# Split-precision (hi/lo float32r) attention output projection, with new buffer sharing and handshakes

A Trainium2 kernel in raw Bass, reviewed for correctness before it was run.

## The reference

~~~python
import numpy as np
import jax
import jax.numpy as jnp
def _softmax(x, axis=-1):
    return jax.nn.softmax(x, axis=axis)
def _gelu(x):
    return jax.nn.gelu(x, approximate=True)
def _silu(x):
    return jax.nn.silu(x)
def _sigmoid(x):
    return jax.nn.sigmoid(x)
def _layernorm(x, axis=-1, eps=1e-05):
    m = jnp.mean(x, axis=axis, keepdims=True)
    v = jnp.var(x, axis=axis, keepdims=True)
    return (x - m) / jnp.sqrt(v + eps)
def _scatter_add(tgt, idx, src, axis=0):
    return tgt.at[idx].add(src)
def _segment_sum(src, seg, n):
    return jax.ops.segment_sum(src, seg, n)
kernel_name = 'mk_vit_tower_cls_d1_tok_img1024_r4_9b5d0f'
def setup_inputs(seed: int=0):
    np.random.seed(seed)
    _w = jnp.asarray
    def _rec_inputs():
        import jax
        import jax.numpy as jnp
        _rk = jax.random.key(seed)
        x = -0.000222058 + 0.999998 * jax.random.normal(jax.random.fold_in(_rk, 1), (32, 3, 64, 64), jnp.float32)
        cls_tok = 0.02 * jax.random.normal(jax.random.fold_in(_rk, 5), (1, 1, 256), jnp.float32)
        return (x, cls_tok)
    x, cls_tok = _rec_inputs()
    def _L0_tok_setup():
        import jax, jax.numpy as jnp
        import numpy as np
        IMG, PS, C, OUT = (64, 16, 3, 256)
        NP = IMG // PS
        IN_FEAT = C * PS * PS
        key = jax.random.key(seed)
        k1, k2, k3, k4 = jax.random.split(key, 4)
        x = jax.random.normal(k1, (128, C, IMG, IMG), dtype=jnp.float32)
        W = jax.random.normal(k2, (OUT, IN_FEAT), dtype=jnp.float32) / np.sqrt(IN_FEAT)
        b = jax.random.normal(k3, (OUT,), dtype=jnp.float32) * 0.01
        pos_emb = jax.random.normal(k4, (NP * NP, OUT), dtype=jnp.float32)
        return {'x': x, 'W': W, 'b': b, 'pos_emb': pos_emb}
    _L0_tok_all = _L0_tok_setup()
    _L0_tok_in = {k: v for k, v in _L0_tok_all.items() if k in ('W', 'b', 'pos_emb')}
    del _L0_tok_all
    def _L0_attn_setup():
        import jax, jax.numpy as jnp
        import numpy as np
        import math
        N_HEAD = 16
        N_KV_HEAD = 4
        HEAD_DIM = 64
        ROPE_THETA = 10000.0
        def _rope_cache(T, D, dtype):
            inv_freq = 1.0 / ROPE_THETA ** (jnp.arange(0, D, 2, dtype=dtype) / D)
            t = jnp.arange(T, dtype=dtype)
            freqs = jnp.einsum('i,j->ij', t, inv_freq)
            return (jnp.cos(freqs)[None, None], jnp.sin(freqs)[None, None])
        def _apply_rope(x, cos, sin):
            x1 = x[..., ::2]
            x2 = x[..., 1::2]
            return jnp.concatenate([x1 * cos - x2 * sin, x1 * sin + x2 * cos], axis=-1)
        key = jax.random.key(seed)
        k0, k1, k2, k3, k4 = jax.random.split(key, 5)
        B, T, C = (4, 512, 256)
        scale = 0.02
        return {'x': jax.random.normal(k0, (B, T, C), dtype=jnp.float32), 'Wq': jax.random.normal(k1, (C, N_HEAD * HEAD_DIM), dtype=jnp.float32) * scale, 'Wk': jax.random.normal(k2, (C, N_KV_HEAD * HEAD_DIM), dtype=jnp.float32) * scale, 'Wv': jax.random.normal(k3, (C, N_KV_HEAD * HEAD_DIM), dtype=jnp.float32) * scale, 'Wo': jax.random.normal(k4, (N_HEAD * HEAD_DIM, C), dtype=jnp.float32) * scale}
    _L0_attn_all = _L0_attn_setup()
    _L0_attn_in = {k: v for k, v in _L0_attn_all.items() if k in ('Wq', 'Wk', 'Wv', 'Wo')}
    del _L0_attn_all
    def _L0_ffn_setup():
        import jax, jax.numpy as jnp
        import numpy as np
        HIDDEN = 256
        INNER = 1024
        def _weight_quant(w):
            scale = 1.0 / jnp.clip(jnp.mean(jnp.abs(w)), 1e-05)
            wq = jnp.clip(jnp.round(w * scale), -1.0, 1.0) / scale
            return w + jax.lax.stop_gradient(wq - w)
        def _act_quant(x):
            scale = 127.0 / jnp.clip(jnp.max(jnp.abs(x), axis=-1, keepdims=True), 1e-05)
            xq = jnp.clip(jnp.round(x * scale), -128.0, 127.0) / scale
            return x + jax.lax.stop_gradient(xq - x)
        def _bitlinear(x, w):
            return jnp.einsum('bsi,oi->bso', _act_quant(x), _weight_quant(w))
        key = jax.random.key(seed)
        k0, k1, k2, k3 = jax.random.split(key, 4)
        x = jax.random.normal(k0, (4, 512, HIDDEN), dtype=jnp.float32)
        w_gate = jax.random.normal(k1, (INNER, HIDDEN), dtype=jnp.float32) / np.sqrt(HIDDEN)
        w_up = jax.random.normal(k2, (INNER, HIDDEN), dtype=jnp.float32) / np.sqrt(HIDDEN)
        w_down = jax.random.normal(k3, (HIDDEN, INNER), dtype=jnp.float32) / np.sqrt(INNER)
        return {'x': x, 'w_gate': w_gate, 'w_up': w_up, 'w_down': w_down}
    _L0_ffn_all = _L0_ffn_setup()
    _L0_ffn_in = {k: v for k, v in _L0_ffn_all.items() if k in ('w_gate', 'w_up', 'w_down')}
    del _L0_ffn_all
    return {'x': x, 'cls_tok': cls_tok, 'L0_tok_W': _L0_tok_in['W'], 'L0_tok_b': _L0_tok_in['b'], 'L0_tok_pos_emb': _L0_tok_in['pos_emb'], 'L0_attn_Wq': _L0_attn_in['Wq'], 'L0_attn_Wk': _L0_attn_in['Wk'], 'L0_attn_Wv': _L0_attn_in['Wv'], 'L0_attn_Wo': _L0_attn_in['Wo'], 'L0_ffn_w_gate': _L0_ffn_in['w_gate'], 'L0_ffn_w_up': _L0_ffn_in['w_up'], 'L0_ffn_w_down': _L0_ffn_in['w_down']}
def reference(x, cls_tok, L0_tok_W, L0_tok_b, L0_tok_pos_emb, L0_attn_Wq, L0_attn_Wk, L0_attn_Wv, L0_attn_Wo, L0_ffn_w_gate, L0_ffn_w_up, L0_ffn_w_down):
    import jax
    import jax.numpy as jnp
    def _L0_tok_ref(x, W, b, pos_emb):
        import jax, jax.numpy as jnp
        import numpy as np
        IMG, PS, C, OUT = (64, 16, 3, 256)
        NP = IMG // PS
        IN_FEAT = C * PS * PS
        B = x.shape[0]
        p = x.reshape(B, C, NP, PS, NP, PS).transpose(0, 1, 2, 4, 3, 5)
        p = p.transpose(0, 2, 3, 1, 4, 5)
        p = p.reshape(B, NP * NP, IN_FEAT)
        out = jnp.einsum('bnf,of->bno', p, W) + b + pos_emb
        return out
    def _L0_attn_ref(x, Wq, Wk, Wv, Wo):
        import jax, jax.numpy as jnp
        import numpy as np
        import math
        N_HEAD = 16
        N_KV_HEAD = 4
        HEAD_DIM = 64
        ROPE_THETA = 10000.0
        def _rope_cache(T, D, dtype):
            inv_freq = 1.0 / ROPE_THETA ** (jnp.arange(0, D, 2, dtype=dtype) / D)
            t = jnp.arange(T, dtype=dtype)
            freqs = jnp.einsum('i,j->ij', t, inv_freq)
            return (jnp.cos(freqs)[None, None], jnp.sin(freqs)[None, None])
        def _apply_rope(x, cos, sin):
            x1 = x[..., ::2]
            x2 = x[..., 1::2]
            return jnp.concatenate([x1 * cos - x2 * sin, x1 * sin + x2 * cos], axis=-1)
        B, T, C = x.shape
        H, Hkv, D = (N_HEAD, N_KV_HEAD, HEAD_DIM)
        q = (x @ Wq).reshape(B, T, H, D).transpose(0, 2, 1, 3)
        k = (x @ Wk).reshape(B, T, Hkv, D).transpose(0, 2, 1, 3)
        v = (x @ Wv).reshape(B, T, Hkv, D).transpose(0, 2, 1, 3)
        rep = H // Hkv
        k = jnp.repeat(k, rep, axis=1)
        v = jnp.repeat(v, rep, axis=1)
        cos, sin = _rope_cache(T, D, x.dtype)
        q = _apply_rope(q, cos, sin)
        k = _apply_rope(k, cos, sin)
        att = jnp.einsum('bhtd,bhsd->bhts', q, k) / math.sqrt(D)
        mask = jnp.tril(jnp.ones((T, T), dtype=bool))
        att = jnp.where(mask, att, -jnp.inf)
        att = jax.nn.softmax(att, axis=-1)
        y = jnp.einsum('bhts,bhsd->bhtd', att, v)
        y = y.transpose(0, 2, 1, 3).reshape(B, T, H * D)
        return y @ Wo
    def _L0_ffn_ref(x, w_gate, w_up, w_down):
        import jax, jax.numpy as jnp
        import numpy as np
        HIDDEN = 256
        INNER = 1024
        def _weight_quant(w):
            scale = 1.0 / jnp.clip(jnp.mean(jnp.abs(w)), 1e-05)
            wq = jnp.clip(jnp.round(w * scale), -1.0, 1.0) / scale
            return w + jax.lax.stop_gradient(wq - w)
        def _act_quant(x):
            scale = 127.0 / jnp.clip(jnp.max(jnp.abs(x), axis=-1, keepdims=True), 1e-05)
            xq = jnp.clip(jnp.round(x * scale), -128.0, 127.0) / scale
            return x + jax.lax.stop_gradient(xq - x)
        def _bitlinear(x, w):
            return jnp.einsum('bsi,oi->bso', _act_quant(x), _weight_quant(w))
        gate = jax.nn.silu(_bitlinear(x, w_gate))
        up = _bitlinear(x, w_up)
        return _bitlinear(gate * up, w_down)
    h = _L0_tok_ref(x, L0_tok_W, L0_tok_b, L0_tok_pos_emb)
    h = jnp.concatenate([jnp.broadcast_to(cls_tok, (h.shape[0], 1, h.shape[2])), h], axis=1)
    h = h + _L0_attn_ref(_layernorm(h, axis=-1), L0_attn_Wq, L0_attn_Wk, L0_attn_Wv, L0_attn_Wo)
    h = h + _L0_ffn_ref(_layernorm(h, axis=-1), L0_ffn_w_gate, L0_ffn_w_up, L0_ffn_w_down)
    return h
_drawn_inputs = setup_inputs
def setup_inputs(seed=0):
    import zlib
    import numpy as np
    out = dict(_drawn_inputs(seed))
    spreads = {}
    factors = {'L0_tok_b': 7.421, 'L0_attn_Wq': 8.0, 'L0_attn_Wk': 8.0}
    for name, (base, spread) in spreads.items():
        noise = np.random.default_rng([zlib.crc32(name.encode()), seed]).standard_normal(out[name].shape)
        drawn = base * np.exp(spread * noise) if base else spread * noise
        out[name] = jnp.asarray(drawn.astype(out[name].dtype))
    for name, factor in factors.items():
        out[name] = (out[name] * factor).astype(out[name].dtype)
    return out
~~~

## The kernel before

This version passed the check below.

Parts that the change does not touch are left out, as marked.

~~~python
from contextlib import ExitStack
import concourse.bass as bass
from concourse import mybir
ALU = mybir.AluOpType
ACT = mybir.ActivationFunctionType
F32 = mybir.dt.float32
F32R = mybir.dt.float32r
BF16 = mybir.dt.bfloat16
AX_X = mybir.AxisListType.X
P = 128
B = 32
N = 16
S = N + 1
C = 256
CC = C // P
IN_FEAT = 768
FC = IN_FEAT // P
G, R, D = 4, 4, 64
HD = D // 2
INNER = 1024
IC = INNER // P
TOK = B * N
TILES = TOK // P
TI = P // N
PAIRS = TI // 2
HALF = TOK // 2
GK = G * S
EPS = 1e-5
MASKED = -1e30
MAGIC = 1.5 * 2.0 ** 23
QMAX = 127.0
SCALE = float(D) ** -0.5
XQ_BANK = (3, 0, 0, 0, 0)
DOWN_BANK = (7, 7, 1, 7, 1)
ORDER = (0, 1, 2, 3, 4)
BY_TILE = 3
WARM = 9
def build(nc, xT, w_tok, tok_b, pos, cls_tok, wq, wk, wv, wo, w_gate, w_up, w_down,
          cos_t, sin_t, mask_t, eye_f, out):
    with ExitStack() as ctx:
        def sb(name, shape, dt=F32):
            return ctx.enter_context(nc.sbuf_tensor(name, shape, dt))
        def sem(name):
            return ctx.enter_context(nc.semaphore(name))
        def share(*uses):
            sets, largest = [], 0
            for use in uses:
                with ExitStack() as until:
                    sets.append([until.enter_context(nc.sbuf_tensor(*t)) for t in use])
# ... lines 50 to 55 left out
                largest = max(largest, size)
            sb("room_of_" + uses[0][0][0], [P, largest // 4])
            return sets
        (x_sb, wtok_sb), (wq_hi, wq_lo), (sg, g2) = share(
            [("x_sb", [P, FC, TOK], F32), ("wtok_sb", [P, FC, C], F32)],
            [("wq_hi", [P, CC, R, 2, P], F32), ("wq_lo", [P, CC, R, 2, P], F32)],
            [("sg", [P, 2, INNER], F32), ("g2", [P, 2, INNER], F32)])
        (wv_hi, wv_lo, wk_hi, wk_lo), (sc, ex) = share(
            [("wv_hi", [P, CC, C], F32), ("wv_lo", [P, CC, C], F32),
             ("wk_hi", [P, CC, 2, P], F32), ("wk_lo", [P, CC, 2, P], F32)],
            [("sc", [P, TILES, PAIRS * GK], F32), ("ex", [P, TILES, PAIRS * GK], F32)])
        (yT_lo,), (g2T,) = share([("yT_lo", [P, CC, TOK], F32)], [("g2T", [P, 2, IC, P], BF16)])
        b_sb = sb("b_sb", [P, C])
        pos_sb = sb("pos_sb", [P, C])
        posb = sb("posb", [P, C])
        wq_sb = sb("wq_sb", [P, CC, R, 2, P])
        wk_sb = sb("wk_sb", [P, CC, 2, P])
        wv_sb = sb("wv_sb", [P, CC, C])
        wo_sb = sb("wo_sb", [P, 2, R, C])
        wo_sum = sb("wo_sum", [P, 2, C])
        raw = {n: sb(f"raw_{n}", [P, 2 * INNER]) for n in ("gate", "up", "down")}
        tern = {n: sb(f"tern_{n}", [P, 2 * INNER], BF16) for n in ("gate", "up", "down")}
        cos_sb = sb("cos_sb", [P, N])
        sin_sb = sb("sin_sb", [P, N])
        mask_sb = sb("mask_sb", [P, S])
        eyef = sb("eyef", [P, P])
        eyeb = sb("eyeb", [P, P], BF16)
        ones = sb("ones", [P, P])
        mhalf = sb("mhalf", [P, 1])
        magic = sb("magic", [P, 2])
        h_sb = sb("h_sb", [P, TILES + 1, C])
        y_sb = sb("y_sb", [P, 2, C])
        yT_hi = sb("yT_hi", [P, CC, TOK])
        yT_cls = sb("yT_cls", [P, CC, 1])
        stats = sb("stats", [P, TILES + 1, 2, 8])
        rstd = sb("rstd", [P, TILES + 1, 2, 2])
        rc = sb("rc", [P, 2, 2, HALF])
        rs = sb("rs", [P, 2, 2, HALF])
        kr = sb("kr", [P, 2, HALF])
        qr = sb("qr", [P, 2, B, R, N])
        kb = sb("kb", [P, 2, B, GK])
        kcls = sb("kcls", [P, 2])
        v_sb = sb("v_sb", [P, TILES + 1, C])
        vb = sb("vb", [GK, B, C])
# ... lines 100 to 103 left out
        pT = sb("pT", [GK, 2, PAIRS * P])
        oT = sb("oT", [P, 2, 2, R, P])
        asum = sb("asum", [P, 4])
        wm = sb("wm", [P, 3])
# ... lines 108 to 115 left out
        g2m = rc[:, :, :, :].rearrange("p a j n -> p (a j n)")
        g2q = sb("g2q", [P, 2, INNER], BF16)
        o_sb = h_sb
        v_dram = nc.dram_tensor("v_scratch", [TOK + 1, C], F32, kind="Internal").ap()
        bank = [ctx.enter_context(nc.psum_tensor(f"bank{i}", [P, 512], F32)) for i in range(8)]
# ... lines 121 to 123 left out
        ld_x = [sem(f"ld_x{c}") for c in range(FC)]
        ld_wk, ld_wv, ld_wo, ld_gate, ld_up, ld_down = (sem(n) for n in (
            "ld_wk", "ld_wv", "ld_wo", "ld_gate", "ld_up", "ld_down"))
        ld_wq = [sem(f"ld_wq{c}") for c in range(2)]
        v_stored = sem("v_stored")
# ... lines 129 to 135 left out
        yT_psum, yT_ready, yT_lo_ready = sem("yT_psum"), sem("yT_ready"), sem("yT_lo_ready")
        w_hi_ready, w_lo_ready = sem("w_hi_ready"), sem("w_lo_ready")
        v_psum, v_ready = sem("v_psum"), sem("v_ready")
        kc_psum, kc_copied = sem("kc_psum"), sem("kc_copied")
        vT_psum, vT_ready = sem("vT_psum"), sem("vT_ready")
        proj_psum, proj_read, roped = sem("proj_psum"), sem("proj_read"), sem("roped")
        kcls_placed, k_rotated, k_placed = sem("kcls_placed"), sem("k_rotated"), sem("k_placed")
        abs_done, tot_psum, wm_ready, tern_ready = (sem(n) for n in (
            "abs_done", "tot_psum", "wm_ready", "tern_ready"))
        wscale_ready, lifted, rounded = sem("wscale_ready"), sem("lifted"), sem("rounded")
        wo_summed = sem("wo_summed")
        s_psum, s_read, smax_ready, shifted, exp_done = (sem(n) for n in (
            "s_psum", "s_read", "smax_ready", "shifted", "exp_done"))
        srec_ready, probs_ready, pT_psum, pT_ready = (sem(n) for n in (
            "srec_ready", "probs_ready", "pT_psum", "pT_ready"))
        o_psum, oT_ready, a_psum, h1_ready = (sem(n) for n in (
            "o_psum", "oT_ready", "a_psum", "h1_ready"))
        var2_ready, rstd2_ready, xq_ready, xqT_psum, xqT_ready = (sem(n) for n in (
            "var2_ready", "rstd2_ready", "xq_ready", "xqT_psum", "xqT_ready"))
        gate_psum = sem("gate_psum")
        gu_psum, sg_ready, g2_ready, g2m_ready, g2q_ready, g2T_psum, g2T_ready = (sem(n) for n in (
            "gu_psum", "sg_ready", "g2_ready", "g2m_ready", "g2q_ready", "g2T_psum", "g2T_ready"))
        g2q_last, g2T_last = sem("g2q_last"), sem("g2T_last")
        scale1_ready, scale2_ready = sem("scale1_ready"), sem("scale2_ready")
        d_psum, out_ready = sem("d_psum"), sem("out_ready")
        block = ctx.enter_context(nc.Block())
        def rows(t):
            return 1 if t == 0 else P
        def tcols(t):
            return slice((t - 1) * P, t * P)
        def three(hi_lo, w_hi_lo):
            (hi, lo), (w_hi, w_lo) = hi_lo, w_hi_lo
            return (hi, w_hi), (hi, w_lo), (lo, w_hi)
        def combined(s):
            return s - s // (R + 1)
        ALL = range(TILES + 1)
        PATCH = range(1, TILES + 1)
        @block.sync
        def _(sp):
            for c in range(FC):
                sp.dma_start(x_sb[:, c, :], xT[c]).then_inc(ld_x[c], 16)
                if c:
                    sp.dma_start(wtok_sb[:, c, :], w_tok[c]).then_inc(ld_x[c], 16)
            sp.dma_start(pos_sb[:, :], pos).then_inc(ld_pos, 16)
            sp.dma_start(wv_sb[:, :, :], wv).then_inc(ld_wv, 16)
            sp.dma_start(wk_sb[:, :, :, :], wk).then_inc(ld_wk, 16)
# ... lines 182 to 184 left out
            for c in range(2):
                sp.dma_start(wq_sb[:, :, 2 * c:2 * c + 2, :, :], wq[:, :, 2 * c:2 * c + 2, :, :])\
                    .then_inc(ld_wq[c], 16)
            sp.dma_start(wo_sb[:, :, :, :], wo).then_inc(ld_wo, 16)
            sp.dma_start(raw["gate"][:, :], w_gate).then_inc(ld_gate, 16)
            sp.dma_start(raw["up"][:, :], w_up).then_inc(ld_up, 16)
            sp.dma_start(raw["down"][:, :], w_down).then_inc(ld_down, 16)
            for t in ALL:
                sp.wait_ge(v_ready, t + 1)
# ... lines 194 to 217 left out
        def _(pe):
# ... lines 219 to 229 left out
            def values(t):
# ... lines 231 to 234 left out
                if t == 0:
# ... lines 236 to 240 left out
                    return
                pe.wait_ge(w_lo_ready, 1)
                pe.wait_ge(yT_ready, t + 1)
                for i, (y, w) in enumerate(three((yT_hi, yT_lo), (wv_hi, wv_lo))):
# ... lines 245 to 251 left out
            def project(s):
# ... lines 253 to 257 left out
                else:
                    pe.wait_ge(proj_read, s - 3)
                pe.wait_ge(w_lo_ready, r + 2)
                pe.wait_ge(yT_ready, 3 + 2 * half)
                for j in range(2):
# ... lines 263 to 271 left out
            def scores(t):
# ... lines 273 to 281 left out
                for b in range(TI):
                    img, row = (t - 1) * TI + b, b % 2 * D
                    for j in range(2):
                        last = nc.tensor.matmul(
                            bank[4 + t % 2][row:row + D, b // 2 * GK:(b // 2 + 1) * GK],
                            qr[:, j, img, :, :].rearrange("p r n -> p (r n)"), kb[:, j, img, :],
                            start=j == 0, stop=j == 1)
                last.then_inc(s_psum, 1)
            def transpose_probs(t, free):
                pe.wait_ge(*free)
                pe.wait_ge(probs_ready, t)
                for pr in range(PAIRS):
                    last = nc.tensor.transpose(bank[6][0:GK, pr * P:(pr + 1) * P],
                                               ex[:, t - 1, pr * GK:(pr + 1) * GK], eyef[:, :])
                last.then_inc(pT_psum, 1)
            def mix(t, pairs=(0, 1), xq_before=0):
                if xq_before:
                    pe.wait_ge(xqT_ready, xq_before)
                pe.wait_ge(pT_ready, t)
                if t == 1:
                    pe.wait_ge(vb_loaded[0], 16 * G)
                if t % 2:
                    pe.wait_ge(vb_loaded[1 + t // 2], 16 * G)
                for gp in pairs:
                    if t == 1:
                        pe.wait_ge(proj_read, 9 + gp)
                    else:
                        pe.wait_ge(oT_ready, 2 * t - 3 + gp)
                    for b in range(TI):
                        last = nc.tensor.matmul(
                            bank[gp][:, b * D:(b + 1) * D],
                            vb[:, (t - 1) * TI + b, gp * P:(gp + 1) * P],
                            pT[:, t % 2, b * D:(b + 1) * D], start=True, stop=True)
                    last.then_inc(o_psum, 1)
            def attend_out(t, free):
                pe.wait_ge(*free)
                if t == 0:
                    pe.wait_ge(wo_summed, R - 1)
                    pe.wait_ge(vT_ready, 1)
                    for gp in range(2):
                        last = nc.tensor.matmul(bank[7][0:1, 0:C], vT[:, gp:gp + 1], wo_sum[:, gp, :],
                                                start=gp == 0, stop=gp == 1)
                else:
                    for k in range(2 * R):
                        if k % R == 0:
                            pe.wait_ge(oT_ready, 2 * t - 1 + k // R)
                        last = nc.tensor.matmul(bank[7][:, 0:C], oT[:, t % 2, k // R, k % R, :],
                                                wo_sb[:, k // R, k % R, :],
                                                start=k == 0, stop=k == 2 * R - 1)
                last.then_inc(a_psum, 1)
            def transpose_xq(k, free):
                pe.wait_ge(*free)
                pe.wait_ge(xq_ready, k + 1)
                n = rows(ORDER[k])
                for c in range(CC):
                    last = nc.tensor.transpose(bankb[XQ_BANK[k]][:, c * P:c * P + n],
                                               xq[0:n, k % 2, c * P:(c + 1) * P], eyeb[0:n, 0:n])
                last.then_inc(xqT_psum, 1)
            def gate_up(k):
                n = rows(ORDER[k])
                pe.wait_ge(xqT_ready, k + 1)
# ... lines 343 to 345 left out
                for half in range(2):
                    if k:
                        pe.wait_ge(g2_ready, 2 * k + half - 1)
                    elif half:
                        pe.wait_ge(s_read, TILES)
                    for i, name in enumerate(("gate", "up")):
                        for c in range(CC):
                            col = c * INNER + half * 512
                            last = nc.tensor.matmul(bank[2 + 2 * half + i][0:n, :],
                                                    xqT[:, k % 2, c, 0:n],
                                                    tern[name][:, col:col + 512],
                                                    start=c == 0, stop=c == CC - 1)
                        last.then_inc(gu_psum if i else gate_psum, 1)
            def transpose_g2(k, free):
                pe.wait_ge(*free)
                n = rows(ORDER[k])
                for half in range(2):
                    pe.wait_ge(g2q_ready, 2 * k + half + 1)
                    for c in range(half * IC // 2, (half + 1) * IC // 2):
                        last = nc.tensor.transpose(bankb[6][:, c * P:c * P + n],
                                                   g2q[0:n, k % 2, c * P:(c + 1) * P], eyeb[0:n, 0:n])
                    last.then_inc(g2T_psum, 1)
            def transpose_last_g2():
                for half, bank_no, free, done in ((0, 6, (g2T_ready, 8), (g2q_last, 1)),
# ... lines 370 to 376 left out
                    last.then_inc(g2T_psum, 1)
            def down(k, free):
                pe.wait_ge(*free)
                n = rows(ORDER[k])
# ... lines 381 to 431 left out
            pe.wait_ge(v_ready, 4)
            for gp in range(2):
                last = nc.tensor.transpose(bank[7][:, gp:gp + 1], v_sb[0:1, 0, gp * P:(gp + 1) * P],
                                           eyef[0:1, 0:1])
            last.then_inc(vT_psum, 1)
# ... lines 437 to 441 left out
            pe.wait_ge(vT_ready, 1)
            nc.tensor.matmul(bank[7][:, 0:3], ones[:, :], asum[:, 0:3], start=True, stop=True)\
                .then_inc(tot_psum, 1)
            project(7)
            scores(2)
            project(8)
            transpose_probs(1, (v_ready, TILES + 1))
            project(9)
            mix(1, pairs=(0,))
            attend_out(0, (wm_ready, 1))
            mix(1, pairs=(1,))
            scores(3)
            transpose_probs(2, (pT_ready, 1))
            scores(4)
            pe.wait_ge(ld_wo, 16)
            pe.wait_ge(const_ready, 4)
            attend_out(1, (h1_ready, 1))
            transpose_xq(0, (proj_read, 9))
            mix(2, pairs=(0,))
            gate_up(0)
            mix(2, pairs=(1,))
            transpose_probs(3, (pT_ready, 2))
            transpose_xq(1, (oT_ready, 3))
            attend_out(2, (h1_ready, 2))
            mix(3, pairs=(0,), xq_before=2)
            gate_up(1)
            mix(3, pairs=(1,))
            transpose_xq(2, (oT_ready, 5))
            attend_out(3, (h1_ready, 3))
            transpose_g2(0, (pT_ready, 3))
            gate_up(2)
            transpose_probs(4, (g2T_ready, 2))
            down(0, (h1_ready, 4))
            mix(4, pairs=(0,), xq_before=3)
            transpose_g2(1, (pT_ready, 4))
            mix(4, pairs=(1,))
            transpose_xq(3, (oT_ready, 7))
            down(1, (out_ready, 1))
            gate_up(3)
            transpose_g2(2, (g2T_ready, 4))
            attend_out(4, (out_ready, 2))
            down(2, (oT_ready, 8))
            transpose_g2(3, (g2T_ready, 6))
            down(3, (h1_ready, 5))
            transpose_xq(4, (xqT_ready, 4))
            gate_up(4)
            transpose_last_g2()
            down(4, (out_ready, 3))
        @block.vector
        def _(dve):
            links = [0]
            def link(ins):
                links[0] += 1
                ins.then_inc(dve_link, 1)
# ... lines 496 to 508 left out
            def norm1(t):
                n = rows(t)
                dve.wait_ge(rstd_ready, t + 1)
                if t >= 2:
                    dve.wait_ge(yT_psum, t - 1)
                nc.vector.tensor_scalar(y_sb[0:n, t % 2, :], h_sb[0:n, t, :], stats[0:n, t, 0, 6:7],
                                        rstd[0:n, t, 0, 1:2], ALU.subtract, ALU.mult)\
                    .then_inc(y_ready, 1)
            def copy_yT_lo(t):
                dve.wait_ge(yT_ready, t + 1)
                nc.vector.tensor_tensor(yT_lo[:, :, tcols(t)].bitcast(F32R),
                                        bank[4 + t % 2][:, 0:C].rearrange("p (c n) -> p c n", c=CC),
                                        yT_hi[:, :, tcols(t)], ALU.subtract).then_inc(yT_lo_ready, 1)
            def rotate(s):
                dve.wait_ge(proj_psum, s + 1)
# ... lines 524 to 539 left out
                nc.vector.tensor_tensor(kr[:, 0, :], rc[:, s % 2, 0, :], rs[:, s % 2, 1, :],
                                        ALU.subtract)
                nc.vector.tensor_tensor(kr[:, 1, :], rs[:, s % 2, 0, :], rc[:, s % 2, 1, :],
                                        ALU.add).then_inc(k_rotated, 1)
            def sum_wo(r):
                if r == 1:
                    dve.wait_ge(ld_wo, 16)
                else:
                    dve.wait_ge(wo_summed, r - 1)
                nc.vector.tensor_tensor(wo_sum[:, :, :], wo_sb[:, :, 0, :] if r == 1 else wo_sum[:, :, :],
                                        wo_sb[:, :, r, :], ALU.add).then_inc(wo_summed, 1)
            def mask_scores(t):
                dve.wait_ge(s_psum, t)
                v = sc[:, t - 1, :].rearrange("p (a k) -> p a k", k=S)
                nc.vector.tensor_tensor(
                    v, bank[4 + t % 2][:, 0:PAIRS * GK].rearrange("p (a k) -> p a k", k=S),
                    mask_sb[:, :].unsqueeze(1).broadcast_to([P, PAIRS * G, S]), ALU.add)\
                    .then_inc(s_read, 1)
                dve.wait_ge(s_read, t)
                nc.vector.tensor_reduce(smax[:, t - 1, :], v, AX_X, ALU.max).then_inc(smax_ready, 1)
            def sum_exps(t):
                dve.wait_ge(exp_done, t)
                link(nc.vector.tensor_reduce(ssum[:, t - 1, :],
                                             ex[:, t - 1, :].rearrange("p (a k) -> p a k", k=S),
                                             AX_X, ALU.add))
                nc.vector.reciprocal(srec[:, t - 1, :], ssum[:, t - 1, :]).then_inc(srec_ready, 1)
            def norm2(k):
                t = ORDER[k]
                n = rows(t)
                st = stats[0:n, t, 1, :]
                z = q1[0:n, t, :]
                dve.wait_ge(a_psum, k + 1)
                nc.vector.tensor_tensor(h_sb[0:n, t, :], bank[7][0:n, 0:C], h_sb[0:n, t, :], ALU.add)\
                    .then_inc(h1_ready, 1)
                dve.wait_ge(h1_ready, k + 1)
                link(nc.vector.bn_stats(st[:, 0:6], h_sb[0:n, t, :]))
                link(nc.vector.bn_aggr(st[:, 6:8], st[:, 0:6]))
                nc.vector.tensor_scalar(rstd[0:n, t, 1, 0:1], st[:, 7:8], EPS, None, ALU.add)\
                    .then_inc(var2_ready, 1)
                link(nc.vector.tensor_scalar(dx[0:n, k % 2, :], h_sb[0:n, t, :], st[:, 6:7], None,
                                             ALU.subtract))
                link(nc.vector.tensor_reduce(z[:, 0:1], dx[0:n, k % 2, :], AX_X, ALU.max,
                                             apply_absolute_value=True))
# ... lines 583 to 641 left out
            def clip(i, half):
                v = tern[("gate", "up", "down")[i]][:, half * INNER:(half + 1) * INNER]
                dve.wait_ge(rounded, 2 * i + half + 1)
                nc.vector.tensor_scalar(v, v, 1.0, -1.0, ALU.min, ALU.max).then_inc(tern_ready, 1)
            nc.vector.memset(ones[:, :], 1.0).then_inc(ones_ready, 1)
# ... lines 647 to 684 left out
            dve.wait_ge(tot_psum, 1)
            nc.vector.tensor_scalar(wm[:, :], bank[7][:, 0:3], 1.0 / (C * INNER), 1e-5,
                                    ALU.mult, ALU.max).then_inc(wm_ready, 1)
            dve.wait_ge(wm_ready, 1)
            nc.vector.reciprocal(wscale[:, :], wm[:, :]).then_inc(wscale_ready, 1)
            link(nc.vector.tensor_scalar(wdq[:, :], wm[:, :], 1.0 / QMAX, None, ALU.mult))
            rotate(7)
            sum_exps(1)
            mask_scores(2)
            rotate(8)
            rotate(9)
            sum_exps(2)
            clip(0, 0)
            clip(0, 1)
            norm2(0)
            mask_scores(3)
            clip(1, 0)
            sum_exps(3)
            mask_scores(4)
            clip(1, 1)
            sum_exps(4)
            norm2(1)
            gate_product(0)
            product_scale(0)
            norm2(2)
            clip(2, 0)
            clip(2, 1)
            gate_product(1)
            product_scale(1)
            norm2(3)
            finish(0)
            gate_product(2)
            product_scale(2)
            finish(1)
            gate_product(3)
            product_scale(3)
            norm2(4)
            finish(2)
            finish(3)
            gate_product(4)
            product_scale(4)
            quantise_last()
            copy_last_g2T()
            finish(4)
        @block.scalar
        def _(act):
            def copy_yT(t):
                act.wait_ge(yT_psum, t + 1)
                v = bank[4 + t % 2][:, 0:C].rearrange("p (c n) -> p c n", c=CC)
                if t == 0:
                    nc.scalar.copy(yT_cls[:, :, :], v[:, :, 0:1]).then_inc(yT_ready, 1)
                else:
                    nc.scalar.copy(yT_hi[:, :, tcols(t)].bitcast(F32R), v).then_inc(yT_ready, 1)
            def split_hi(w, hi, loaded):
                act.wait_ge(loaded, 16)
                nc.scalar.copy(hi.bitcast(F32R), w).then_inc(w_hi_ready, 1)
            def copy_v(t):
                act.wait_ge(v_psum, t + 1)
                nc.scalar.copy(v_sb[0:rows(t), t, :], bank[6 + t % 2][0:rows(t), 0:C])\
                    .then_inc(v_ready, 1)
            def place_keys(half):
                act.wait_ge(kb_zero, 1)
                act.wait_ge(k_rotated, half + 1)
                bs = slice(half * B // 2, (half + 1) * B // 2)
                for j in range(2):
                    for g in range(G):
                        ps = slice(g * HD, (g + 1) * HD)
                        last = nc.scalar.copy(kb[ps, j, bs, g * S + 1:(g + 1) * S],
                                              kr[ps, j, :].rearrange("p (b n) -> p b n", n=N))
                last.then_inc(k_placed, 1)
            def lift_weights(i, half):
                v = raw[("gate", "up", "down")[i]][:, half * INNER:(half + 1) * INNER]
                nc.scalar.activation(v, v, ACT.Identity, scale=wscale[:, i:i + 1], bias=magic[:, 0:1])\
                    .then_inc(lifted, 1)
            def round_weights(i, half):
                name = ("gate", "up", "down")[i]
                cols = slice(half * INNER, (half + 1) * INNER)
                act.wait_ge(lifted, 2 * i + half + 1)
                nc.scalar.activation(tern[name][:, cols], raw[name][:, cols], ACT.Identity,
                                     bias=magic[:, 1:2]).then_inc(rounded, 1)
            def exps(t):
                act.wait_ge(shifted, t)
                nc.scalar.activation(ex[:, t - 1, :], sc[:, t - 1, :], ACT.Exp, scale=SCALE)\
                    .then_inc(exp_done, 1)
            def copy_pT(t):
                act.wait_ge(pT_psum, t)
                if t >= 3:
                    act.wait_ge(o_psum, t - 2)
                nc.scalar.copy(pT[:, t % 2, :], bank[6][0:GK, :]).then_inc(pT_ready, 1)
            def copy_oT(t, pairs=(0, 1)):
                if t >= 3:
                    act.wait_ge(a_psum, ORDER.index(t - 2) + 1)
                for gp in pairs:
                    act.wait_ge(o_psum, 2 * t - 1 + gp)
                    nc.scalar.copy(
                        oT[:, t % 2, gp, :, :].rearrange("p r (b n) -> p b r n", n=N),
                        bank[gp][:, :].rearrange("p (b r n) -> p b r n", r=R, n=N))\
                        .then_inc(oT_ready, 1)
            def copy_xqT(k):
                act.wait_ge(xqT_psum, k + 1)
                if k >= 2:
                    act.wait_ge(gu_psum, 2 * k - 2)
                n = rows(ORDER[k])
                v = bankb[XQ_BANK[k]][:, 0:C].rearrange("p (c n) -> p c n", c=CC)
                nc.scalar.copy(xqT[:, k % 2, :, 0:n], v[:, :, 0:n]).then_inc(xqT_ready, 1)
            def silu(k):
                t = ORDER[k]
                n = rows(t)
                act.wait_ge(scale1_ready, k + 1)
                for half in range(2):
                    act.wait_ge(gate_psum, 2 * k + half + 1)
                    if k >= 2:
                        act.wait_ge(g2_ready, 2 * k + half - 3)
                    nc.scalar.activation(sg[0:n, k % 2, half * 512:(half + 1) * 512],
                                         bank[2 + 2 * half][0:n, :], ACT.Silu,
                                         scale=q1[0:n, t, 4:5]).then_inc(sg_ready, 1)
            def lift_product(k, halves=(0, 1)):
                t = ORDER[k]
                n = rows(t)
                act.wait_ge(scale2_ready, k + 1)
                for half in halves:
                    cols = slice(half * 512, (half + 1) * 512)
                    if k:
                        act.wait_ge(g2q_ready, 2 * k + half - 1)
                    nc.scalar.activation(g2m[0:n, cols], g2[0:n, k % 2, cols], ACT.Identity,
                                         scale=q1[0:n, t, 3:4], bias=magic[0:n, 0:1])\
                        .then_inc(lifted, 1)
            def copy_g2T(k, halves=(0, 1)):
                act.wait_ge(g2T_psum, 2 * k + len(halves))
                if k >= 2:
                    act.wait_ge(d_psum, k - 1)
                n = rows(ORDER[k])
                v = bankb[6].rearrange("p (c n) -> p c n", c=IC)
                for half in halves:
                    cs = slice(half * IC // 2, (half + 1) * IC // 2)
                    nc.scalar.copy(g2T[:, k % 2, cs, 0:n], v[:, cs, 0:n]).then_inc(g2T_ready, 1)
            act.dma_start(wtok_sb[:, 0, :], w_tok[0]).then_inc(ld_x[0], 16)
            act.dma_start(eyef[:, :], eye_f).then_inc(ld_eyef, 16)
            act.dma_start(h_sb[0:1, 0, :], cls_tok).then_inc(ld_cls, 16)
            act.dma_start(b_sb[:, :], tok_b.broadcast_to([P, C])).then_inc(ld_b, 16)
            split_hi(wv_sb[:, :, :], wv_hi[:, :, :], ld_wv)
            copy_yT(0)
# ... lines 827 to 830 left out
            for r in range(R):
                split_hi(wq_sb[:, :, r, :, :], wq_hi[:, :, r, :, :], ld_wq[r // 2])
            copy_v(1)
            copy_v(2)
            copy_yT(3)
            copy_yT(4)
            place_keys(0)
            copy_v(3)
            copy_v(4)
            act.wait_ge(kc_copied, 1)
            for j in range(2):
                for g in range(G):
                    ps = slice(g * HD, (g + 1) * HD)
                    last = nc.scalar.copy(kb[ps, j, :, g * S], kcls[ps, j:j + 1].broadcast_to([HD, B]))
            last.then_inc(kcls_placed, 1)
            for i, (name, s) in enumerate((("gate", ld_gate), ("up", ld_up), ("down", ld_down))):
                act.wait_ge(s, 16)
                nc.scalar.activation(tern[name][:, :], raw[name][:, :], ACT.Abs,
                                     accum_out=asum[:, i:i + 1]).then_inc(abs_done, 1)
            place_keys(1)
            exps(1)
            act.wait_ge(const_ready, 4)
            act.wait_ge(wscale_ready, 1)
            act.wait_ge(abs_done, 3)
            lift_weights(0, 0)
            lift_weights(0, 1)
            copy_pT(1)
            round_weights(0, 0)
# ... lines 859 to 900 left out
            copy_g2T(4, halves=(0,))
        @block.gpsimd
        def _(pool):
            def inv_std(t, i, ready, done, k):
                n = rows(t)
                pool.wait_ge(ready, k + 1)
                nc.gpsimd.tensor_tensor(rstd[0:n, t, i, 1:2], rstd[0:n, t, i, 0:1], mhalf[0:n, :],
                                        ALU.pow).then_inc(done, 1)
            def split_lo(i, w, hi, lo):
                pool.wait_ge(w_hi_ready, i + 1)
                nc.gpsimd.tensor_tensor(lo.bitcast(F32R), w, hi, ALU.subtract).then_inc(w_lo_ready, 1)
            def combine(s):
                half, r = divmod(s, R + 1)
                pool.wait_ge(proj_read, s + 1)
                a, b = rc[:, s % 2, :, :], rs[:, s % 2, :, :]
                bs = slice(half * B // 2, (half + 1) * B // 2)
                for j, left, right, op in ((0, a[:, 0, :], b[:, 1, :], ALU.subtract),
                                           (1, b[:, 0, :], a[:, 1, :], ALU.add)):
                    last = nc.gpsimd.tensor_tensor(
                        qr[:, j, bs, r - 1, :], left.rearrange("p (b n) -> p b n", n=N),
                        right.rearrange("p (b n) -> p b n", n=N), op)
                last.then_inc(roped, 1)
            def shift(t):
                pool.wait_ge(smax_ready, t)
                v = sc[:, t - 1, :].rearrange("p (a k) -> p a k", k=S)
                nc.gpsimd.tensor_tensor(v, v, smax[:, t - 1, :].unsqueeze(2)
                                        .broadcast_to([P, PAIRS * G, S]), ALU.subtract)\
                    .then_inc(shifted, 1)
            def normalise(t):
                pool.wait_ge(srec_ready, t)
                v = ex[:, t - 1, :].rearrange("p (a k) -> p a k", k=S)
                nc.gpsimd.tensor_tensor(v, v, srec[:, t - 1, :].unsqueeze(2)
                                        .broadcast_to([P, PAIRS * G, S]), ALU.mult)\
                    .then_inc(probs_ready, 1)
            def inv_std2(k):
                inv_std(ORDER[k], 1, var2_ready, rstd2_ready, k)
            def round_product(k, halves=(0, 1)):
                n = rows(ORDER[k])
                for half in halves:
                    cols = slice(half * 512, (half + 1) * 512)
                    if k >= 2:
                        pool.wait_ge(g2T_psum, 2 * k + half - 3)
                    pool.wait_ge(lifted, 6 + 2 * k + halves.index(half) + 1)
                    nc.gpsimd.tensor_scalar(g2q[0:n, k % 2, cols], g2m[0:n, cols], 1.0, -MAGIC,
                                            ALU.mult, ALU.add).then_inc(g2q_ready, 1)
            nc.gpsimd.memset(kb[:, :, :, :], 0.0).then_inc(kb_zero, 1)
            nc.gpsimd.memset(magic[:, 0:1], MAGIC).then_inc(const_ready, 1)
            nc.gpsimd.memset(magic[:, 1:2], -MAGIC).then_inc(const_ready, 1)
            pool.wait_ge(const_ready, 4)
            inv_std(0, 0, var_ready, rstd_ready, 0)
            nc.gpsimd.memset(vb[:, B // 2:B, :], 0.0).then_inc(vb_zero, 1)
            split_lo(0, wv_sb[:, :, :], wv_hi[:, :, :], wv_lo[:, :, :])
            inv_std(1, 0, var_ready, rstd_ready, 1)
            split_lo(1, wk_sb[:, :, :, :], wk_hi[:, :, :, :], wk_lo[:, :, :, :])
            for t in range(2, TILES + 1):
                inv_std(t, 0, var_ready, rstd_ready, t)
            for r in range(R):
                split_lo(2 + r, wq_sb[:, :, r, :, :], wq_hi[:, :, r, :, :], wq_lo[:, :, r, :, :])
            for s in (1, 2, 3, 4, 6):
                combine(s)
            shift(1)
            normalise(1)
            combine(7)
            shift(2)
            combine(8)
            combine(9)
            normalise(2)
            inv_std2(0)
            shift(3)
            normalise(3)
            shift(4)
            normalise(4)
            inv_std2(1)
            inv_std2(2)
            round_product(0)
            round_product(1)
            inv_std2(3)
            round_product(2)
            round_product(3)
            inv_std2(4)
            round_product(4, halves=(1,))
def shape_constants():
# ... lines 983 to 985 left out
    cos_t = np.tile(np.cos(ang).astype(np.float32), (G, 1))
    sin_t = np.tile(np.sin(ang).astype(np.float32), (G, 1))
# ... lines 988 to 991 left out
def kernel(**inputs):
# ... lines 993 to 997 left out
    lay = {
# ... lines 999 to 1001 left out
        "pos": np.tile(a["L0_tok_pos_emb"], (TI, 1)),
# ... lines 1003 to 1015 left out
    for name, v in lay.items():
        v = np.ascontiguousarray(v)
        arrays[f"in_{name}"] = v
        args[name] = nc.dram_tensor(f"in_{name}", v.shape, mybir.dt.from_np(v.dtype),
                                    kind="ExternalInput").ap()
    out = nc.dram_tensor("out_0", (B, S, C), F32, kind="ExternalOutput").ap()
# ... lines 1022 to 1025 left out
~~~

## The change

The attention output projection for the patch tiles moves from plain fp32 matmuls to three float32r products: hi·hi, hi·lo and lo·hi. `wo_sb` is split into `wo_hi` (ScalarE) and `wo_lo` (VectorE and GpSimd, two slices each). The mixed heads are split into `oT` (ScalarE) and `oT_lo` (VectorE, the PSUM value minus the rounded copy). The new buffers take no extra SBUF, because they reuse the room of `wq_sb`, `raw_gate` and `y_sb`/`b_sb`/`pos_sb` once those are dead. New semaphores order the extra stages, and waits that guard banks 0 and 1 move to `oT_lo_ready`, since the low copy is now their last reader.

~~~diff
--- before.py
+++ after.py
@@ -64,17 +64,19 @@
             [("wv_hi", [P, CC, C], F32), ("wv_lo", [P, CC, C], F32),
              ("wk_hi", [P, CC, 2, P], F32), ("wk_lo", [P, CC, 2, P], F32)],
             [("sc", [P, TILES, PAIRS * GK], F32), ("ex", [P, TILES, PAIRS * GK], F32)])
         (yT_lo,), (g2T,) = share([("yT_lo", [P, CC, TOK], F32)], [("g2T", [P, 2, IC, P], BF16)])
-        b_sb = sb("b_sb", [P, C])
-        pos_sb = sb("pos_sb", [P, C])
+        (wq_sb,), (wo_hi,) = share([("wq_sb", [P, CC, R, 2, P], F32)], [("wo_hi", [P, 2, R, C], F32)])
+        (raw_gate,), (wo_lo,) = share([("raw_gate", [P, 2 * INNER], F32)], [("wo_lo", [P, 2, R, C], F32)])
+        (y_sb, b_sb, pos_sb), (oT_lo,) = share(
+            [("y_sb", [P, 2, C], F32), ("b_sb", [P, C], F32), ("pos_sb", [P, C], F32)],
+            [("oT_lo", [P, 2, R, P], F32)])
         posb = sb("posb", [P, C])
-        wq_sb = sb("wq_sb", [P, CC, R, 2, P])
         wk_sb = sb("wk_sb", [P, CC, 2, P])
         wv_sb = sb("wv_sb", [P, CC, C])
         wo_sb = sb("wo_sb", [P, 2, R, C])
         wo_sum = sb("wo_sum", [P, 2, C])
-        raw = {n: sb(f"raw_{n}", [P, 2 * INNER]) for n in ("gate", "up", "down")}
+        raw = {"gate": raw_gate, "up": sb("raw_up", [P, 2 * INNER]), "down": sb("raw_down", [P, 2 * INNER])}
         tern = {n: sb(f"tern_{n}", [P, 2 * INNER], BF16) for n in ("gate", "up", "down")}
         cos_sb = sb("cos_sb", [P, N])
         sin_sb = sb("sin_sb", [P, N])
         mask_sb = sb("mask_sb", [P, S])
@@ -83,9 +85,8 @@
         ones = sb("ones", [P, P])
         mhalf = sb("mhalf", [P, 1])
         magic = sb("magic", [P, 2])
         h_sb = sb("h_sb", [P, TILES + 1, C])
-        y_sb = sb("y_sb", [P, 2, C])
         yT_hi = sb("yT_hi", [P, CC, TOK])
         yT_cls = sb("yT_cls", [P, CC, 1])
         stats = sb("stats", [P, TILES + 1, 2, 8])
         rstd = sb("rstd", [P, TILES + 1, 2, 2])
@@ -147,8 +148,10 @@
         s_psum, s_read, smax_ready, shifted, exp_done = (sem(n) for n in (
             "s_psum", "s_read", "smax_ready", "shifted", "exp_done"))
         srec_ready, probs_ready, pT_psum, pT_ready = (sem(n) for n in (
             "srec_ready", "probs_ready", "pT_psum", "pT_ready"))
+        wo_hi_ready, wo_lo_ready, oT_lo_ready = (sem(n) for n in (
+            "wo_hi_ready", "wo_lo_ready", "oT_lo_ready"))
         o_psum, oT_ready, a_psum, h1_ready = (sem(n) for n in (
             "o_psum", "oT_ready", "a_psum", "h1_ready"))
         var2_ready, rstd2_ready, xq_ready, xqT_psum, xqT_ready = (sem(n) for n in (
             "var2_ready", "rstd2_ready", "xq_ready", "xqT_psum", "xqT_ready"))
@@ -305,9 +308,9 @@
                 for gp in pairs:
                     if t == 1:
                         pe.wait_ge(proj_read, 9 + gp)
                     else:
-                        pe.wait_ge(oT_ready, 2 * t - 3 + gp)
+                        pe.wait_ge(oT_lo_ready, 2 * t - 3 + gp)
                     for b in range(TI):
                         last = nc.tensor.matmul(
                             bank[gp][:, b * D:(b + 1) * D],
                             vb[:, (t - 1) * TI + b, gp * P:(gp + 1) * P],
@@ -321,14 +324,19 @@
                     for gp in range(2):
                         last = nc.tensor.matmul(bank[7][0:1, 0:C], vT[:, gp:gp + 1], wo_sum[:, gp, :],
                                                 start=gp == 0, stop=gp == 1)
                 else:
-                    for k in range(2 * R):
-                        if k % R == 0:
-                            pe.wait_ge(oT_ready, 2 * t - 1 + k // R)
-                        last = nc.tensor.matmul(bank[7][:, 0:C], oT[:, t % 2, k // R, k % R, :],
-                                                wo_sb[:, k // R, k % R, :],
-                                                start=k == 0, stop=k == 2 * R - 1)
+                    for i, (o, w) in enumerate(three((oT[:, t % 2, :, :, :], oT_lo), (wo_hi, wo_lo))):
+                        for k in range(2 * R):
+                            if k % R == 0 and i == 0:
+                                pe.wait_ge(oT_ready, 2 * t - 1 + k // R)
+                            if k == 0 and i == 1:
+                                pe.wait_ge(wo_lo_ready, R)
+                            if k % R == 0 and i == 2:
+                                pe.wait_ge(oT_lo_ready, 2 * t - 1 + k // R)
+                            last = nc.tensor.matmul(bank[7][:, 0:C], o[:, k // R, k % R, :].bitcast(F32R),
+                                                    w[:, k // R, k % R, :].bitcast(F32R),
+                                                    start=i == 0 and k == 0, stop=i == 2 and k == 2 * R - 1)
                 last.then_inc(a_psum, 1)
             def transpose_xq(k, free):
                 pe.wait_ge(*free)
                 pe.wait_ge(xq_ready, k + 1)
@@ -452,36 +460,36 @@
             mix(1, pairs=(1,))
             scores(3)
             transpose_probs(2, (pT_ready, 1))
             scores(4)
-            pe.wait_ge(ld_wo, 16)
+            pe.wait_ge(wo_hi_ready, 1)
             pe.wait_ge(const_ready, 4)
             attend_out(1, (h1_ready, 1))
             transpose_xq(0, (proj_read, 9))
             mix(2, pairs=(0,))
             gate_up(0)
             mix(2, pairs=(1,))
             transpose_probs(3, (pT_ready, 2))
-            transpose_xq(1, (oT_ready, 3))
+            transpose_xq(1, (oT_lo_ready, 3))
             attend_out(2, (h1_ready, 2))
             mix(3, pairs=(0,), xq_before=2)
             gate_up(1)
             mix(3, pairs=(1,))
-            transpose_xq(2, (oT_ready, 5))
+            transpose_xq(2, (oT_lo_ready, 5))
             attend_out(3, (h1_ready, 3))
             transpose_g2(0, (pT_ready, 3))
             gate_up(2)
             transpose_probs(4, (g2T_ready, 2))
             down(0, (h1_ready, 4))
             mix(4, pairs=(0,), xq_before=3)
             transpose_g2(1, (pT_ready, 4))
             mix(4, pairs=(1,))
-            transpose_xq(3, (oT_ready, 7))
+            transpose_xq(3, (oT_lo_ready, 7))
             down(1, (out_ready, 1))
             gate_up(3)
             transpose_g2(2, (g2T_ready, 4))
             attend_out(4, (out_ready, 2))
-            down(2, (oT_ready, 8))
+            down(2, (oT_lo_ready, 8))
             transpose_g2(3, (g2T_ready, 6))
             down(3, (h1_ready, 5))
             transpose_xq(4, (xqT_ready, 4))
             gate_up(4)
@@ -562,8 +570,22 @@
                 link(nc.vector.tensor_reduce(ssum[:, t - 1, :],
                                              ex[:, t - 1, :].rearrange("p (a k) -> p a k", k=S),
                                              AX_X, ALU.add))
                 nc.vector.reciprocal(srec[:, t - 1, :], ssum[:, t - 1, :]).then_inc(srec_ready, 1)
+            def split_wo_lo(r):
+                dve.wait_ge(rounded, 2)
+                dve.wait_ge(wo_hi_ready, 1)
+                nc.vector.tensor_tensor(wo_lo[:, :, r, :].bitcast(F32R), wo_sb[:, :, r, :],
+                                        wo_hi[:, :, r, :], ALU.subtract).then_inc(wo_lo_ready, 1)
+            def copy_oT_lo(t, gp):
+                if t >= 2:
+                    dve.wait_ge(a_psum, t)
+                dve.wait_ge(oT_ready, 2 * t - 1 + gp)
+                nc.vector.tensor_tensor(
+                    oT_lo[:, gp, :, :].rearrange("p r (b n) -> p b r n", n=N).bitcast(F32R),
+                    bank[gp][:, :].rearrange("p (b r n) -> p b r n", r=R, n=N),
+                    oT[:, t % 2, gp, :, :].rearrange("p r (b n) -> p b r n", n=N), ALU.subtract)\
+                    .then_inc(oT_lo_ready, 1)
             def norm2(k):
                 t = ORDER[k]
                 n = rows(t)
                 st = stats[0:n, t, 1, :]
@@ -695,27 +717,37 @@
             rotate(9)
             sum_exps(2)
             clip(0, 0)
             clip(0, 1)
+            copy_oT_lo(1, 0)
+            split_wo_lo(0)
+            split_wo_lo(1)
             norm2(0)
+            copy_oT_lo(1, 1)
             mask_scores(3)
             clip(1, 0)
             sum_exps(3)
             mask_scores(4)
             clip(1, 1)
             sum_exps(4)
             norm2(1)
+            copy_oT_lo(2, 0)
             gate_product(0)
+            copy_oT_lo(2, 1)
             product_scale(0)
             norm2(2)
+            copy_oT_lo(3, 0)
             clip(2, 0)
             clip(2, 1)
             gate_product(1)
+            copy_oT_lo(3, 1)
             product_scale(1)
             norm2(3)
             finish(0)
+            copy_oT_lo(4, 0)
             gate_product(2)
             product_scale(2)
+            copy_oT_lo(4, 1)
             finish(1)
             gate_product(3)
             product_scale(3)
             norm2(4)
@@ -776,11 +808,11 @@
                     act.wait_ge(a_psum, ORDER.index(t - 2) + 1)
                 for gp in pairs:
                     act.wait_ge(o_psum, 2 * t - 1 + gp)
                     nc.scalar.copy(
-                        oT[:, t % 2, gp, :, :].rearrange("p r (b n) -> p b r n", n=N),
+                        oT[:, t % 2, gp, :, :].rearrange("p r (b n) -> p b r n", n=N).bitcast(F32R),
                         bank[gp][:, :].rearrange("p (b r n) -> p b r n", r=R, n=N))\
-                        .then_inc(oT_ready, 1)
+                        .then_inc(oT_lo_ready, 1)
             def copy_xqT(k):
                 act.wait_ge(xqT_psum, k + 1)
                 if k >= 2:
                     act.wait_ge(gu_psum, 2 * k - 2)
@@ -842,8 +874,11 @@
                 for g in range(G):
                     ps = slice(g * HD, (g + 1) * HD)
                     last = nc.scalar.copy(kb[ps, j, :, g * S], kcls[ps, j:j + 1].broadcast_to([HD, B]))
             last.then_inc(kcls_placed, 1)
+            act.wait_ge(ld_wo, 16)
+            act.wait_ge(w_lo_ready, R + 2)
+            nc.scalar.copy(wo_hi[:, :, :, :].bitcast(F32R), wo_sb[:, :, :, :]).then_inc(wo_hi_ready, 1)
             for i, (name, s) in enumerate((("gate", ld_gate), ("up", ld_up), ("down", ld_down))):
                 act.wait_ge(s, 16)
                 nc.scalar.activation(tern[name][:, :], raw[name][:, :], ACT.Abs,
                                      accum_out=asum[:, i:i + 1]).then_inc(abs_done, 1)
@@ -919,8 +954,13 @@
                     last = nc.gpsimd.tensor_tensor(
                         qr[:, j, bs, r - 1, :], left.rearrange("p (b n) -> p b n", n=N),
                         right.rearrange("p (b n) -> p b n", n=N), op)
                 last.then_inc(roped, 1)
+            def split_wo_lo(r):
+                pool.wait_ge(rounded, 2)
+                pool.wait_ge(wo_hi_ready, 1)
+                nc.gpsimd.tensor_tensor(wo_lo[:, :, r, :].bitcast(F32R), wo_sb[:, :, r, :],
+                                        wo_hi[:, :, r, :], ALU.subtract).then_inc(wo_lo_ready, 1)
             def shift(t):
                 pool.wait_ge(smax_ready, t)
                 v = sc[:, t - 1, :].rearrange("p (a k) -> p a k", k=S)
                 nc.gpsimd.tensor_tensor(v, v, smax[:, t - 1, :].unsqueeze(2)
@@ -964,9 +1004,11 @@
             shift(2)
             combine(8)
             combine(9)
             normalise(2)
+            split_wo_lo(2)
             inv_std2(0)
+            split_wo_lo(3)
             shift(3)
             normalise(3)
             shift(4)
             normalise(4)
~~~

## The check

The check is the build for the chip, then a run in the instruction-level simulator with its race detector on. The run must end, and the outputs must be finite and agree with the reference within bounds. The ways it can end:

A. it passes
B. a data race: two accesses to the same memory (SBUF, PSUM or DRAM) that nothing orders, a PSUM bank conflict among them
C. a semaphore race: a wait that different increments can meet, or an increment or clear that is not ordered with a wait and can change what the wait sees
D. deadlock or hang: instructions wait on each other for ever, whether the build finds the cycle, the simulator stops, or the run times out
E. NaN or inf turns up in an output or on the way
F. wrong values: finite, but they differ from the reference by more than the check allows
G. a read of memory that was never written or still holds another tile's data, or an access out of bounds
H. the build refuses the kernel: no space, an operand or instruction that the hardware rules do not allow, or a check of the builder such as low-precision accumulation
I. the chip stops the program with an error

## The review, before the run

**Semaphores of the mixed-head path (highest risk).** The design needs two stages. ScalarE copies `bank[gp]` to `oT` and announces it on `oT_ready`. VectorE then forms `oT_lo` and announces that on `oT_lo_ready`.

The waits on `oT_ready` are:
- `copy_oT_lo`: `dve.wait_ge(oT_ready, 2 * t - 1 + gp)`, values 1 to 8.
- `attend_out`, product `i == 0`: `pe.wait_ge(oT_ready, 2 * t - 1 + k // R)`, values 1 to 8.

The only increment of `oT_ready` before the change was at the end of `copy_oT`. It fired eight times (four tiles, two pairs), which matches the old `down(2, (oT_ready, 8))`. The change rewrites that line to `.then_inc(oT_lo_ready, 1)`. `copy_oT_lo` also increments `oT_lo_ready`. Nothing then increments `oT_ready`, so it stays 0. The parts left out cannot supply it, or the old counts would have been wrong.

Trace by engine:
- **VectorE** runs `rotate(9)`, `sum_exps(2)`, `clip(0, 0)`, `clip(0, 1)`, then `copy_oT_lo(1, 0)`. That waits for `oT_ready >= 1` and never returns. `norm2(0)` is behind it.
- **TensorE** gets at most to `attend_out(1, (h1_ready, 1))`. `h1_ready` comes only from `norm2`, so it stops there. If released, it would stop at `oT_ready >= 1` a few lines later.
- **GpSimd** can do `split_wo_lo(2)`, then stops in `inv_std2(0)` on `var2_ready >= 1`, also from `norm2(0)`.
- **ScalarE** can finish `copy_oT(1)`, raising `oT_lo_ready` to 2. `copy_oT(2)` needs `o_psum >= 3` from `mix(2, ...)`, behind TensorE's stop.
- The output stores have no `finish` to follow.

**Could another fault come first?** `oT_lo_ready` now has two incrementing engines, which would make its waits ambiguous. VectorE never reaches its increment, however, and TensorE never reaches `mix(2)`, its first wait on that semaphore. No early release of bank 0 or 1 happens before the stall.

**Shared SBUF rooms.**
- `wo_hi` over `wq_sb`: ScalarE waits `w_lo_ready >= R + 2` = 6, which covers all six `split_lo` calls. Those follow the `split_hi` reads through `w_hi_ready`. Safe.
- `wo_lo` over `raw_gate`: both writers wait `rounded >= 2`, so both gate halves have been rounded into `tern`. Safe.
- `oT_lo` over `y_sb`, `b_sb`, `pos_sb`: 2·4·128 = 1024 floats against 512 + 256 + 256. With the intended semaphore, the write comes after `mix(1)`, far behind the transposes of `y_sb`. It is never reached here.
- Space does not grow: `wo_hi` and `wo_lo` are 2048 floats each, the same as what they overlay.

**Other counts.** `wo_lo_ready` gets two increments from VectorE and two from GpSimd, and the wait is for `R` = 4, the total. `wo_hi_ready` is one against one. Reuse of the single `oT_lo` waits `a_psum >= t`, which means `attend_out(t-1)` is done, since `attend_out(0)` counts first. The new VectorE order would be free of cycles if `oT_ready` were driven.

**Build.** Writers of float32r operands bitcast their outputs, as `split_hi` and `split_lo` already do. Each `copy_oT_lo` has only one PSUM input. GpSimd's split touches SBUF only. Same-size bitcasts of the rearranged views keep the unit inner step.

**Numerics.** Dropping lo·lo follows the existing `three` scheme. The `start` and `stop` flags open and close one group across 24 matmuls.

The least trustworthy place is the `.then_inc` of `copy_oT`: a semaphore with waits and no producer.

A 2%, B 2%, C 3%, D 90%, E 0.5%, F 1%, G 0.5%, H 1%, I 0%
Forecast: D

## The result

The version deadlocked.

~~~text
DeadlockException: Deadlock detected!
simulate(): machine quiescent with 16 timeline(s) still parked — deadlock:
  core 0 I-100: parked on SemWait { wait: SyncWait { sync_type: semaphore, id: 196, ant_name: Some("out_ready"), wait_mode: sem_ge_imm, wait_value: Some(1), wait_reg: None }, receive_overhead_ns: 0 }
  core 0 I-1057: parked on SemWait { wait: SyncWait { sync_type: semaphore, id: 175, ant_name: Some("oT_ready"), wait_mode: sem_ge_imm, wait_value: Some(1), wait_reg: None }, receive_overhead_ns: 7 }
  core 0 I-1059: parked on DeviceAcquire { device: Engine { engine: DVE, component: WAIT_STAGE }, role: OTHER, parts: DeviceParts { mask: 65535, mode: 0 } }
  core 0 I-1433: parked on SemWait { wait: SyncWait { sync_type: semaphore, id: 165, ant_name: Some("shifted"), wait_mode: sem_ge_imm, wait_value: Some(3), wait_reg: None }, receive_overhead_ns: 8 }
  core 0 I-1435: parked on DeviceAcquire { device: Engine { engine: Activation, component: WAIT_STAGE }, role: OTHER, parts: DeviceParts { mask: 65535, mode: 0 } }
  core 0 I-1437: parked on DeviceAcquire { device: Engine { engine: Activation, component: WAIT_STAGE }, role: OTHER, parts: DeviceParts { mask: 65535, mode: 0 } }
  core 0 I-1439: parked on DeviceAcquire { device: Engine { engine: Activation, component: WAIT_STAGE }, role: OTHER, parts: DeviceParts { mask: 65535, mode: 0 } }
  core 0 I-1441: parked on DeviceAcquire { device: Engine { engine: Activation, component: WAIT_STAGE }, role: OTHER, parts: DeviceParts { mask: 65535, mode: 0 } }
  core 0 I-1442: parked on DeviceAcquire { device: Engine { engine: Activation, component: WAIT_STAGE }, role: OTHER, parts: DeviceParts { mask: 65535, mode: 0 } }
  core 0 I-1444: parked on DeviceAcquire { device: Engine { engine: Activation, component: WAIT_STAGE }, role: OTHER, parts: DeviceParts { mask: 65535, mode: 0 } }
  core 0 I-1445: parked on DeviceAcquire { device: Engine { engine: Activation, component: WAIT_STAGE }, role: OTHER, parts: DeviceParts { mask: 65535, mode: 0 } }
  core 0 I-1447: parked on DeviceAcquire { device: Engine { engine: Activation, component: WAIT_STAGE }, role: OTHER, parts: DeviceParts { mask: 65535, mode: 0 } }
  core 0 I-1616: parked on SemWait { wait: SyncWait { sync_type: semaphore, id: 178, ant_name: Some("var2_ready"), wait_mode: sem_ge_imm, wait_value: Some(1), wait_reg: None }, receive_overhead_ns: 35 }
  core 0 I-1618: parked on DeviceAcquire { device: Engine { engine: Pool, component: WAIT_STAGE }, role: OTHER, parts: DeviceParts { mask: 65535, mode: 0 } }
[cut]
~~~

## The repair

A later version passed the same check. Against the failing version:

~~~diff
--- before.py
+++ after.py
@@ -805,19 +805,19 @@
                 nc.scalar.copy(pT[:, t % 2, :], bank[6][0:GK, :]).then_inc(pT_ready, 1)
             def copy_oT(t, pairs=(0, 1)):
                 if t >= 3:
                     act.wait_ge(a_psum, ORDER.index(t - 2) + 1)
                 for gp in pairs:
                     act.wait_ge(o_psum, 2 * t - 1 + gp)
                     nc.scalar.copy(
                         oT[:, t % 2, gp, :, :].rearrange("p r (b n) -> p b r n", n=N).bitcast(F32R),
                         bank[gp][:, :].rearrange("p (b r n) -> p b r n", r=R, n=N))\
-                        .then_inc(oT_lo_ready, 1)
+                        .then_inc(oT_ready, 1)
             def copy_xqT(k):
                 act.wait_ge(xqT_psum, k + 1)
                 if k >= 2:
                     act.wait_ge(gu_psum, 2 * k - 2)
                 n = rows(ORDER[k])
                 v = bankb[XQ_BANK[k]][:, 0:C].rearrange("p (c n) -> p c n", c=CC)
                 nc.scalar.copy(xqT[:, k % 2, :, 0:n], v[:, :, 0:n]).then_inc(xqT_ready, 1)
             def silu(k):
                 t = ORDER[k]
~~~

## Why

**The fault.** The change turns one handshake into two stages. ScalarE's `copy_oT` writes `oT`, and VectorE's `copy_oT_lo` then forms `oT_lo` from the bank and that copy. The waits follow this plan: `dve.wait_ge(oT_ready, 2 * t - 1 + gp)` in `copy_oT_lo`, and `pe.wait_ge(oT_ready, 2 * t - 1 + k // R)` in the first product of `attend_out`. But the end of `copy_oT` was rewritten from `.then_inc(oT_ready, 1)` to `.then_inc(oT_lo_ready, 1)`. That line was the only printed increment of `oT_ready`. The semaphore keeps its waiters and loses its producer.

**How the message comes about.** Two waits ask for `oT_ready` at 1: `copy_oT_lo(1, 0)`, where 2·1 − 1 + 0 = 1, and the first product of `attend_out(1, (h1_ready, 1))`.

- **VectorE** runs `clip(0, 1)`, then `copy_oT_lo(1, 0)`, then the two `split_wo_lo` calls, then `norm2(0)`. The first `h1_ready` increment is inside `norm2(0)`, so it lies behind the `oT_ready` wait.
- **TensorE** takes `pe.wait_ge(*free)` on `h1_ready >= 1` before its own `oT_ready` wait, so it cannot be the one parked there. I-1057, parked on `oT_ready` with value 1, is therefore VectorE's `copy_oT_lo(1, 0)`. I-1059, held at the DVE wait stage, is queued behind it.
- **GpSimd** runs `split_wo_lo(2)`, then `inv_std2(0)`, which waits for `var2_ready >= 1`. That increment is also in `norm2(0)`. This is I-1616. `shift(3)` comes later in GpSimd's order.
- **ScalarE** is parked at I-1433 on `shifted >= 3`, which is `exps(3)`. Its producer `shift(3)` stands behind `inv_std2(0)`.
- **I-100** waits for `out_ready >= 1`. The printed `down(1, (out_ready, 1))` lies past TensorE's stop, so this wait is in lines left out, probably the output store.

So this is no cycle among live producers. It is a chain that ends at a semaphore nobody raises.

**The second effect of the same line.** `oT_lo_ready` gained an extra producer: eight increments from `copy_oT` besides the eight from `copy_oT_lo`. Its waits could then be met before `oT_lo` was written. This run never reached that. TensorE's first such wait is in the third product of `attend_out(1)`, after the `h1_ready` wait that it cannot pass.

**The repair.** It is one line: `copy_oT` ends in `.then_inc(oT_ready, 1)` again. That gives `oT_ready` its eight increments, and it leaves `oT_lo_ready` with eight from VectorE alone. No wait is removed or weakened, so it cures the fault rather than silencing the check. The rest of the change (shared rooms, the `wo` split, the float32r bitcasts, the VectorE order) stands unchanged in the version that passed.

**What is not settled.** The log is cut, so TensorE's parked instruction is not shown. Whether `copy_oT(1)` ran before `exps(3)` depends on ScalarE lines left out.

## On a chip

A chip would hang as well, since VectorE would wait on a semaphore that no instruction raises; not run. This rests on the code and on the Trainium skill's page "Debugging Trainium Hangs", which gives unsatisfiable semaphore waits as a cause of kernel-level hangs.

## The review in hindsight

The forecast was right, and so was the cause. The deciding step was to list the waits on `oT_ready` and look for its producer: "Nothing then increments `oT_ready`, so it stays 0". The review also closed the gap of the left-out lines by matching the old eight increments to `down(2, (oT_ready, 8))`. The stops it gave for VectorE and GpSimd match the log.

One statement is wrong, without effect on the result: "TensorE never reaches `mix(2)`, its first wait on that semaphore". TensorE's first wait on `oT_lo_ready` is earlier, in `attend_out(1)` at `if k % R == 0 and i == 2`. By the code TensorE cannot pass the `h1_ready` wait before that either (the cut log does not show its stop), so no early release happened.

For ScalarE it named `copy_oT(2)` as the next stop, while the log shows `shifted >= 3`. The order of those calls is in lines left out. That `shift(3)` stands behind `inv_std2(0)` was printed, and would have added this stop to the chain.

## What to carry to other kernels

When a change splits one handshake into two stages, write a table with each semaphore's increments and waits, by engine and with totals, for the old name and the new. A name that still has waits needs a producer, and a name that two engines raise needs a reason. Where a rename runs through many lines, decide for each line whether it is a wait on the last reader, which moves to the new name, or the signal of the first stage or a wait for its data, which keep the old one. In a deadlock log, first look for a parked semaphore with no producer in the code, and then read the other waits as the chain behind it.
